# A change to a kernel

A Trainium2 kernel in raw Bass. Each change is traced through the code before it is run; then its result is given, and at the end why.

## The inputs

The reference program's inputs, by name, type and shape:

~~~text
x: float32 [4, 512, 128]
ctx_1024: float32 [4, 77, 128]
L0_xattn_Wq: float32 [128, 128]
L0_xattn_bq: float32 [128]
L0_xattn_Wk: float32 [128, 128]
L0_xattn_bk: float32 [128]
L0_xattn_Wv: float32 [128, 128]
L0_xattn_bv: float32 [128]
L0_xattn_Wo: float32 [128, 128]
L0_xattn_bo: float32 [128]
L0_ffn_w_router: float32 [8, 128]
L0_ffn_Wg: float32 [8, 256, 128]
L0_ffn_Wu: float32 [8, 256, 128]
L0_ffn_Wd: float32 [8, 128, 256]
L0_ffn_sg: float32 [256, 128]
L0_ffn_su: float32 [256, 128]
L0_ffn_sd: float32 [128, 256]
L1_attn_W_qkv: float32 [384, 128]
L1_xattn_ln_media_w: float32 [128]
L1_xattn_ln_media_b: float32 [128]
L1_xattn_ln_lat_w: float32 [128]
L1_xattn_ln_lat_b: float32 [128]
L1_xattn_Wq: float32 [128, 1024]
L1_xattn_bq: float32 [1024]
L1_xattn_Wkv: float32 [128, 2048]
L1_xattn_bkv: float32 [2048]
L1_xattn_Wout: float32 [1024, 128]
L1_xattn_bout: float32 [128]
L1_ffn_cn_w1: float32 [128, 128]
L1_ffn_cn_b1: float32 [128]
L1_ffn_cn_w2: float32 [128, 64]
L1_ffn_cn_b2: float32 [64]
L1_ffn_cn_w3: float32 [64, 32]
L1_ffn_cn_b3: float32 [32]
L1_ffn_cn_w4: float32 [32, 1]
L1_ffn_cn_b4: float32 [1]
L1_ffn_gc_w1: float32 [128, 64]
L1_ffn_gc_b1: float32 [64]
L1_ffn_gc_w2: float32 [64, 32]
L1_ffn_gc_b2: float32 [32]
L1_ffn_gc_w3: float32 [32, 1]
L1_ffn_gc_b3: float32 [1]
L1_ffn_adaptive_range: float32 [1]
~~~

## The kernel

This version passes the check below. Parts that the changes do not touch are left out, as marked.

~~~python
from contextlib import ExitStack
import concourse.bass as bass
from concourse import mybir
F32 = mybir.dt.float32
F32R = mybir.dt.float32r
U32 = mybir.dt.uint32
ACT = mybir.ActivationFunctionType
ALU = mybir.AluOpType
AX = mybir.AxisListType
P = 128
B, S, D = 4, 512, 128
NT = S // P
TILES = B * NT
CK = 77
NH = 16
DH = D // NH
DW = 64
INNER = NH * DW
NHP = NH // 2
PAIRS = B * NHP
KEYS = S + CK
KEYS_PAD = KEYS + 1
KB = (KEYS + P - 1) // P
E, HID = 8, 256
# ... lines 25 to 38 left out
LN_KEYS = ([("A", b) for b in range(B)] + [("media", 0)] + [("B", b) for b in range(B)]
           + [("C", b) for b in range(B)] + D_NORMS
           + [("E", b) for b in range(B)] + [("F", b) for b in range(B)])
LN = {key: n for n, key in enumerate(LN_KEYS)}
# ... lines 43 to 50 left out
        at = CK * h
# ... lines 52 to 89 left out
        for kind, b in between0(tt):
# ... lines 91 to 111 left out
        for kind, b in between0(tt):
# ... lines 113 to 128 left out
LA, LV = lane_a_tasks(), lane_v_tasks()
SLOTS = 2 * KB
STEPS = PAIRS
MAX_UNITS = {0: [0], 1: [1, 2], 2: [3, 4], 3: [5, 6], 4: [7], 5: [8, 9]}
OD_STEPS = {(0, 8): (1, 0), (0, 9): (1, 1), (2, 9): (2, 0), (3, 9): (2, 1), (5, 9): (3, 0), (6, 9): (3, 1)}
LAT_STEPS = {1: 1, 4: 2, 7: 3}
NORM_STEPS = {(p, slot): (i, b) for p, b in LAT_STEPS.items() for i, slot in enumerate((1, 3, 4, 6))}
def step_tasks(p):
    t = {}
    if p + 2 < PAIRS:
        t[0], t[3], t[5] = [("Q", p + 2)], [("K", p + 2)], [("Kt", p + 2)]
    if p + 1 < PAIRS:
        t[6] = [("c", p + 1)]
    b, hp = divmod(p, NHP)
    if b + 1 < B and hp >= NHP - KB:
        j = hp - (NHP - KB)
        t[2] = [("V", b + 1, 2 * j)]
        t[7] = [("V", b + 1, 2 * j + 1)]
    if b == 0 and hp < NHP - KB:
        for slot, j in ((2, 2 * hp), (7, 2 * hp + 1)):
            if j < KB:
                t[slot] = [("V", 0, 2 * j + 1)]
    if p:
        t[8] = [("oT", p - 1)]
    if b and hp == 0:
        t[9] = [("yE", b - 1)]
    for slot in range(8, SLOTS):
        if (p, slot) in OD_STEPS:
            t.setdefault(slot, []).append(("oD",) + OD_STEPS[p, slot])
    if p in LAT_STEPS:
        t.setdefault(9, []).append(("latT", LAT_STEPS[p]))
    return t
def splits(tasks, slot):
    now = [(key, 0) for key in tasks.get(slot, []) if key[0] in ("Q", "K", "Kt")]
    return ([(key, 1) for key in tasks.get(slot - 1, []) if key[0] in ("Q", "K")] + now
            + [(key, 1) for key, _ in now if key[0] == "Kt"])
PROLOGUE = ([("Q", 0), ("K", 0), ("Kt", 0), ("soft",), ("V", 0, 0), ("max", 0), ("max", 1), ("V", 0, 2), ("max", 2), ("max", 3),
             ("V", 0, 4), ("max", 4), ("max", 5), ("V", 0, 6), ("max", 6), ("max", 7), ("V", 0, 8), ("max", 8), ("max", 9),
             ("qT", 2), ("c", 0), ("kv", 2), ("Q", 1), ("qT", 3), ("K", 1), ("kv", 3), ("Kt", 1)])
EPILOGUE = [("oT", PAIRS - 1), ("yE", B - 1)]
def proj_tasks():
    t = [key for key in PROLOGUE if key[0] not in ("max", "soft", "qT")]
    for p in range(STEPS):
        for slot in range(SLOTS):
            t += step_tasks(p).get(slot, [])
    return {key: n for n, key in enumerate(t + EPILOGUE)}
PJ = proj_tasks()
def decoder(nc, x, ctx, wq0, bq0, wk0, bk0, wv0, bv0, wo0, bo0, w_router, w_g, w_u, w_d, s_g, s_u, s_d, w_qkv,
# ... lines 177 to 179 left out
    with es:
        def sb(name, shape, dt=F32):
            return es.enter_context(nc.sbuf_tensor(name, shape, dt))
        def sem(name):
            return es.enter_context(nc.semaphore(name))
# ... lines 185 to 187 left out
        XS = {"0": X_EVEN, "A": X_ODD, "B": X_EVEN, "C": X_ODD, "D": X_EVEN, "E": X_ODD}
        xt_at = nc.sbuf_base
        XT = sb("XT", [P, B, S])
# ... lines 191 to 198 left out
        MEDT = sb("MEDT", [P, B, KEYS_PAD - S])
        st = sb("st", [P, 2, NT, 6])
        mv = sb("mv", [P, len(LN), NT, 2])
        ve = sb("ve", [P, len(LN), NT])
        rs = sb("rs", [P, len(LN), NT])
# ... lines 204 to 210 left out
        iota = sb("iota", [P, E])
# ... lines 212 to 217 left out
        wrT = sb("wrT", [P, E])
        lnw = sb("lnw", [P, 4])
        wout1s = sb("wout1s", [P, INNER // P, D])
        b1s = sb("b1s", [P, 3, INNER // P])
# ... lines 222 to 236 left out
        lg = sb("lg", [P, B, NT, E])
        top = sb("top", [P, B, NT, E])
        topi = sb("topi", [P, B, NT, E], U32)
# ... lines 240 to 243 left out
        eq = sb("eq", [P, 2, NT, E])
        comb = sb("comb", [P, B, NT, E])
# ... lines 246 to 253 left out
        QA = [[sb(f"QA{r}{h}", [P, S], F32R) for h in range(2)] for r in range(3)]
        KA = [[sb(f"KA{r}{h}", [P, KEYS_PAD], F32R) for h in range(2)] for r in range(3)]
        QB = [[sb(f"QB{r}{h}", [P, S], F32R) for h in range(2)] for r in range(3)]
        KBt = [[sb(f"KB{r}{h}", [P, KEYS_PAD], F32R) for h in range(2)] for r in range(3)]
# ... lines 258 to 263 left out
        VXA = sb("VXA", [P, 2, KB, NH, DW + 1])
        NW = HB * EXPERTS * D
        vflat = VXA[:].rearrange("p a j h d -> p (a j h d)")
# ... lines 267 to 272 left out
        XHI = over("XHI", reg_at + 4 * (6400 - 2 * S), [P, 2, S])
        XLO = over("XLO", xt_at, [P, B, S])
        WQHI, WQLO = over("WQHI", big_at + 4 * 5184, [P, INNER]), over("WQLO", wq1_at, [P, INNER])
        MEDHI, MEDLO = over("MEDHI", big_at + 4 * 6208, [P, B, KEYS_PAD - S]), over("MEDLO", medt_at, [P, B, KEYS_PAD - S])
        WKVHI, WKVLO = over("WKVHI", big_at + 4 * 3072, [P, 2 * INNER]), over("WKVLO", reg_at + 4 * (6400 - 2 * INNER), [P, 2 * INNER])
        LATHI, LATLO = over("LATHI", x_odd_at, [P, B, S]), over("LATLO", xt_at, [P, B, S])
# ... lines 279 to 289 left out
        bv1b = BIG[:, 5120:5120 + NHP * P].rearrange("p (c n) -> p c n", c=NHP)
# ... lines 291 to 304 left out
        OT = REG[:, 0:NHP * S].rearrange("p (c n) -> p c n", c=NHP)
# ... lines 306 to 312 left out
        PS = es.enter_context(nc.psum_tensor("PS", [P, 8, 512], F32))
        def bank_a(n):
            return PS[:, 4 + n % 2, :]
        def bank_v(n):
            return PS[:, 6 + n % 2, :]
        x_in = [sem(f"x_in{b}") for b in range(B)]
        ctx_in, w0_in, moe_in, qkv_in, perc_in, cn_in, wkv_in = (sem(n) for n in ("ctx_in", "w0_in", "moe_in", "qkv_in", "perc_in", "cn_in", "wkv_in"))
        consts = sem("consts")
        a_full, a_free, v_full, v_free = (sem(n) for n in ("a_full", "a_free", "v_full", "v_free"))
        var_ready, rstd_ready, x_ready = sem("var_ready"), sem("rstd_ready"), sem("x_ready")
        dve_seq, act_seq = sem("dve_seq"), sem("act_seq")
        sq_ready, ss_ready, rn_ready, diag_ready = (sem(n) for n in ("sq_ready", "ss_ready", "rn_ready", "diag_ready"))
        dots_ready, sim_ready, exp_ready = sem("dots_ready"), sem("sim_ready"), sem("exp_ready")
        xr_ready = sem("xr_ready")
        wide_hi, wide_lo, lathi_ready, latlo_ready, med_ready = (sem(n) for n in ("wide_hi", "wide_lo", "lathi_ready", "latlo_ready", "med_ready"))
        uphi_ready, uplo_ready, xhi_ready, xlo_ready = (sem(n) for n in ("uphi_ready", "uplo_ready", "xhi_ready", "xlo_ready"))
        vbd_in, bv1_ready, setup_done = (sem(n) for n in ("vbd_in", "bv1_ready", "setup_done"))
        s0_ready, s0_sub, p0_ready = (sem(n) for n in ("s0_ready", "s0_sub", "p0_ready"))
        dl_ready, etop_ready = sem("dl_ready"), sem("etop_ready")
# ... lines 332 to 338 stand in the diff
        gs_ready, coef_ready, state_ready, out_sem = (sem(n) for n in ("gs_ready", "coef_ready", "state_ready", "out_sem"))
        block = es.enter_context(nc.Block())
        N_W0, N_MOE, N_QKV, N_PERC, N_CN = 16 * 8, 16 * 6, 16 * 2, 16 * 10, 16 * 15
        WIDE = ([(wq1s[:, 512 * n:512 * n + 512], WQHI[:, 512 * n:512 * n + 512], WQLO[:, 512 * n:512 * n + 512]) for n in range(2)]
                + [(MEDT[:], MEDHI[:], MEDLO[:])]
                + [(wkv1s[:, 512 * n:512 * n + 512], WKVHI[:, 512 * n:512 * n + 512], WKVLO[:, 512 * n:512 * n + 512]) for n in range(4)])
        N_CONST = 20
        N_VBD = 16 * len(value_pieces())
        N_POOL = 23
        N_E_OPERANDS = 20
        def xtile(k, b):
            return XS[k][:, NT * b:NT * b + NT, :]
        @block.sync
        def _(sp):
            for b in range(B):
                sp.dma_start(XS["0"][:, NT * b:NT * b + NT, :], x[b].rearrange("(t p) d -> p t d", p=P)).then_inc(x_in[b], 16)
            sp.dma_start(ctx_sb[:], ctx.rearrange("b k d -> k b d")).then_inc(ctx_in, 16)
            for dst, src in ((wq0s, wq0), (wk0s, wk0), (wv0s, wv0), (wo0s, wo0)):
                sp.dma_start(dst[:], src).then_inc(w0_in, 16)
            for n, src in enumerate((bq0, bk0, bv0)):
                sp.dma_start(b0s[:, n:n + 1], src.rearrange("(p a) -> p a", a=1)).then_inc(w0_in, 16)
            sp.dma_start(bo0s[:], bo0.partition_broadcast(P)).then_inc(w0_in, 16)
            ne = HB * E * P
            for dst, src, shared in ((wgT, w_g, s_g), (wuT, w_u, s_u), (wdT, w_d, s_d)):
                flat = dst.rearrange("p k d -> p (k d)")
                sp.dma_start(flat[:, 0:ne], src).then_inc(moe_in, 16)
# ... lines 365 to 367 left out
            for n, src in enumerate((med_w, med_b, lat_w, lat_b)):
                sp.dma_start(lnw[:, n:n + 1], src.rearrange("(p a) -> p a", a=1)).then_inc(perc_in, 16)
            sp.dma_start(wq1s[:], wq1).then_inc(perc_in, 16)
            sp.dma_start(wout1s[:], wout1).then_inc(perc_in, 16)
            sp.dma_start(b1s[:, 0, :], bq1).then_inc(perc_in, 16)
            sp.dma_start(b1s[:, 1, :], bkv1[:, 0:NHP]).then_inc(perc_in, 16)
            sp.dma_start(b1s[:, 2, :], bkv1[:, NHP:2 * NHP]).then_inc(perc_in, 16)
            sp.dma_start(bout1s[:], bout1.partition_broadcast(P)).then_inc(perc_in, 16)
            sp.wait_ge(consts, N_CONST)
            for dst, src in ((cn1, cw1), (cn2, cw2), (cn3, cw3), (gn1, gw1), (gn2, gw2)):
                sp.dma_start(dst[0:src.shape[0], 0:src.shape[1]], src).then_inc(cn_in, 16)
            sp.dma_start(w4col[:, 0:1], cw4).then_inc(cn_in, 16)
            sp.dma_start(w4col[:, 1:2], gw3).then_inc(cn_in, 16)
            for n, src in enumerate((cb1_, cb2_, cb3_)):
                sp.dma_start(cnb[0:src.shape[0], n:n + 1], src.rearrange("(p a) -> p a", a=1)).then_inc(cn_in, 16)
            sp.dma_start(cnb[:, 3:4], cb4_.partition_broadcast(P)).then_inc(cn_in, 16)
            for n, src in enumerate((gb1, gb2)):
                sp.dma_start(gnb[0:src.shape[0], n:n + 1], src.rearrange("(p a) -> p a", a=1)).then_inc(cn_in, 16)
            sp.dma_start(gnb[:, 2:3], gb3.partition_broadcast(P)).then_inc(cn_in, 16)
            sp.dma_start(ar1[:], arange.partition_broadcast(P)).then_inc(cn_in, 16)
            sp.wait_ge(v_free, LV["v0",] + 1)
# ... lines 389 to 393 left out
            for p in range(PAIRS):
                r = p % 3
                sp.wait_ge(pj_free, PJ["c", p] + 1)
                for h in range(2):
                    row = DW * (1 - h)
                    sp.dma_start(QB[r][h][row:row + 1, :].bitcast(F32).rearrange("a (t n) -> a t n", t=NT),
                                 crow[NT * h:NT * h + NT, p % 2, :]).then_inc(c_in[r], 16)
            for b in range(B):
                sp.wait_ge(x_ready, LN["F", b] + 1)
# ... lines 403 to 405 left out
        def _(pool):
# ... lines 407 to 417 left out
            pool.iota(topi[:, 0, 0, :], pattern=[[1, E]], base=0, channel_multiplier=0).then_inc(consts, 1)
# ... lines 419 to 431 left out
            def settled(ins):
                setup[0] += 1
                ins.then_inc(setup_done, 1)
                pool.wait_ge(setup_done, setup[0])
            def last_layers():
                pool.wait_ge(cn_in, N_CN)
                settled(pool.tensor_copy(cn4[0:32, :], w4col[:, 0:1].broadcast_to([32, P])))
                settled(pool.tensor_copy(gn3[:], w4col[:, 1:2].broadcast_to([32, P])))
            def rstd(key):
                n = LN[key]
                rows = CK if key[0] == "media" else P
                pool.wait_ge(var_ready, n + 1)
                pool.tensor_tensor(rs[0:rows, n, :], ve[0:rows, n, :], half_neg[0:rows, 0:NT], ALU.pow).then_inc(rstd_ready, 1)
# ... lines 445 to 448 left out
            settled(pool.tensor_copy(bv0b[:], b0s[:, 2:3].broadcast_to([P, P])))
            for r in range(3):
                for h in range(2):
                    lo = DW * (1 - h)
                    settled(pool.memset(QB[r][h][lo:lo + DW, :].bitcast(F32), 0.0))
                    settled(pool.memset(KBt[r][h][lo:lo + DW, :].bitcast(F32), 0.0))
            for r in range(3):
                for h in range(2):
                    lo = DW * (1 - h)
                    settled(pool.memset(KBt[r][h][lo:lo + 1, :].bitcast(F32), 1.0))
            for b in range(B):
                rstd(("A", b))
            rstd(("media", 0))
            pool.wait_ge(v_free, LV["cb0",] + 1)
            def residual0(b):
                pool.wait_ge(a_full, LA["xT", "B", b] + 1)
                pool.tensor_tensor(xtile("A", b), xtile("A", b), CB0[:].unsqueeze(1).broadcast_to([P, NT, D]), ALU.add).then_inc(xr_ready, 1)
            for b in range(B - 1):
                residual0(b)
            def split_x(b):
                pool.wait_ge(xhi_ready, b + 1)
                pool.wait_ge(v_full, LV["router", b] + 1)
                pool.tensor_tensor(XLO[:, b, :], XT[:, b, :], XHI[:, b % 2, :].bitcast(F32), ALU.subtract).then_inc(xlo_ready, 1)
            def split_w(e):
                pool.wait_ge(uphi_ready, e + 1)
                blocks = slice(HB * e, HB * e + HB)
# ... lines 475 to 480 left out
            def split_lat(b):
                pool.wait_ge(lathi_ready, b + 1)
                pool.tensor_tensor(LATLO[:, b, :], LATT[:, b, :], LATHI[:, b, :].bitcast(F32), ALU.subtract).then_inc(latlo_ready, 1)
            rstd(("B", 0))
# ... lines 485 to 488 left out
            rstd(("B", 1))
# ... lines 490 to 492 left out
            rstd(("B", 2))
            rstd(("B", 3))
            def invert(b):
                pool.wait_ge(ssq_ready, b + 1)
                pool.tensor_tensor(SSQ[b], SSQ[b], half_neg[:, 0:1].broadcast_to([P, NSQ]), ALU.pow).then_inc(pow_ready, 1)
            pool.memset(VXv[:, :, :, D:D + 1], 1.0).then_inc(vx_ones, 1)
            for b in range(B):
                rstd(("C", b))
                if b < 2:
                    split_x(b + 2)
                if b < B - 1:
                    invert(b)
                if b == 0:
                    for n in range(3):
                        split_wide(n)
            split_wide(3)
            split_wide(4)
            rstd(("D", 0))
            rstd(("lat", 0))
            split_lat(0)
            split_wide(5)
# ... lines 514 to 533 stand in the diff
        @block.scalar
        def _(act):
            def evac(key, dst, rows=P, cols=512, func=ACT.Copy, shape=None, **kw):
                n = LA[key]
                act.wait_ge(a_full, n + 1)
                src = bank_a(n)[0:rows, 0:cols]
                if shape:
                    src = src.rearrange(shape[0], **shape[1])
                act.activation(dst, src, func, **kw).then_inc(a_free, 1)
            act.wait_ge(consts, N_CONST)
            for b in range(B):
                act.wait_ge(x_in[b], 16)
                for t in range(NT):
                    tt = NT * b + t
                    act.activation(BIG[:, 2048 + 128 * tt:2048 + 128 * tt + 128], XS["0"][:, tt, :], ACT.Square,
                                   accum_out=ss[:, tt:tt + 1]).then_inc(sq_ready, 1)
            for b in range(B):
                evac(("xT", "A", b), XT[:, b, :])
            for b in range(B):
# ... lines 553 to 561 left out
            def queries0(b):
                evac(("qT0", b), QT0[:, b, :], func=ACT.Identity, bias=b0s[:, 0:1])
# ... lines 564 to 575 left out
            def split_w(e):
                if e == 0:
                    act.wait_ge(moe_in, N_MOE)
                blocks = slice(HB * e, HB * e + HB)
# ... lines 580 to 582 left out
            for tt in range(TILES):
                if tt >= 2:
                    act.wait_ge(v_full, LV["pv0", tt - 2] + 1)
# ... lines 586 to 595 left out
                for kind, b in between0(tt):
                    if kind == "cT":
                        evac(("cT", b), C0T[:, b, :])
                    elif kind == "x":
                        input0(b)
                    elif kind == "q":
                        queries0(b)
                    elif kind == "media":
                        act.wait_ge(perc_in, N_PERC)
                        evac(("mediaT",), MEDT[:, :, 0:CK], cols=B * CK, shape=("p (b k) -> p b k", {"k": CK}),
                             func=ACT.Identity, scale=lnw[:, 0:1], bias=lnw[:, 1:2])
                        act.wait_ge(a_free, LA["mediaT",] + 1)
                        act.activation(MEDT[:, :, CK:CK + 1], MEDT[:, :, CK - 1:CK], ACT.Copy).then_inc(med_ready, 1)
                    elif kind == "xC":
# ... lines 610 to 630 left out
            for n in range(B * EXPERTS * HB):
# ... lines 632 to 634 left out
                act.activation(SG[:, n % 4, :], PS[:, n % 2, :], ACT.Silu).then_inc(silu_ready, 1)
# ... lines 636 to 645 left out
                if n == HB * EXPERTS + 2:
                    act.wait_ge(v_full, LV["cb1",] + 1)
# ... lines 648 to 659 left out
            def soft_ln(b):
                act.wait_ge(spe_ready, 2 * b + 2)
                act.activation(QD[:, b], QD[:, b], ACT.Ln, bias=ones[:, 0:1])
                act.activation(KD[:, b], KD[:, b], ACT.Ln, bias=ones[:, 0:1]).then_inc(sp_ready, 1)
            def latents(b):
                evac(("latT", b), LATT[:, b, :], func=ACT.Identity, scale=lnw[:, 2:3], bias=lnw[:, 3:4])
# ... lines 666 to 670 left out
                soft_ln(b)
            last = B - 1
            evac(("qT", 0), QTD[:, 0, :])
            evac(("qT", 1), QTD[:, 1, :])
            act.wait_ge(v_full, LV["down", B - 1, E] + 1)
            act.wait_ge(wkv_in, 16)
            split_wide(3)
            split_wide(4)
            evac(("xT", "D", last), XT[:, last, :])
            qkv(last)
            act.wait_ge(ssq_ready, B)
            act.activation(SSQ[last], SSQ[last], ACT.Ln, scale=LN_SCALE).then_inc(act_seq, 1)
            act.wait_ge(act_seq, 1)
            act.activation(SSQ[last], SSQ[last], ACT.Exp, scale=-0.5, bias=lnb[:]).then_inc(lnorm_ready, 1)
            split_wide(5)
            split_wide(6)
            latents(0)
            def hi(key, h):
# ... lines 689 to 706 stand in the diff
            for key in PROLOGUE:
                if key[0] in ("Q", "K", "Kt"):
                    for h in range(2):
                        hi(key, h)
                elif key[0] == "soft":
                    for b in range(2, B):
                        soft_exp(b)
                    for b in range(2, B):
                        soft_ln(b)
                elif key[0] == "qT":
                    evac(key, QTD[:, key[1], :])
            for p in range(STEPS):
                tasks = step_tasks(p)
                for slot in range(SLOTS):
                    g = SLOTS * p + slot
                    j = slot % KB
                    rows = min(P, KEYS - P * j)
                    act.wait_ge(sw_ready, g + 1)
                    if g >= 4:
                        act.wait_ge(pv_ready, g - 3)
                    act.activation(PX[0:rows, g % 4, :], PS[0:rows, g % 2, :], ACT.Exp, scale=SCALE_W).then_inc(pw_ready, 1)
                    for key, h in splits(tasks, slot):
                        hi(key, h)
                    if slot == 1 and p - 1 in LAT_STEPS:
                        lat_lead(LAT_STEPS[p - 1])
# ... lines 732 to 735 left out
            global_layers = ((gact1[:], 64, ACT.Gelu, 1.0 / S, gnb[0:64, 0:1]), (gact2[:], 32, ACT.Gelu, 1.0, gnb[0:32, 1:2]),
# ... lines 737 to 739 left out
            for c, group, layer in [(c, group, layer) for c in range(CYCLES) for group in coupling_groups(c) for layer in range(4)]:
                dst, func, scale, bias = layers[layer]
                for b in group:
# ... lines 743 to 746 left out
                    evac(("cn", c, layer, b), dst[:, b, :], func=func, scale=scale, bias=bias)
                if c == 0 and layer < 3:
                    if layer == 2:
                        act.wait_ge(coef_ready, 1)
                    gdst, rows, func, scale, bias = global_layers[layer]
                    evac(("gn", layer), gdst, rows=rows, cols=B, func=func, scale=scale, bias=bias)
        @block.vector
        def _(dve):
# ... lines 755 to 759 left out
            def norm_stats(key, src, rows=P):
                n = LN[key]
                for t in range(NT):
                    ins = dve.bn_stats(out=st[0:rows, n % 2, t, :], in_=src[0:rows, t, :])
# ... lines 764 to 768 left out
            def norm_apply(key, src, dst, rows=P):
                n = LN[key]
                dve.wait_ge(rstd_ready, n + 1)
                for t in range(NT):
                    ins = dve.tensor_scalar(dst[0:rows, t, :], src[0:rows, t, :], mv[0:rows, n, t, 0:1], rs[0:rows, n, t:t + 1],
# ... lines 774 to 779 left out
            for b in range(B):
                dve.wait_ge(sq_ready, NT * (b + 1))
                cols = slice(NT * b, NT * b + NT)
# ... lines 783 to 787 left out
            def sims(b):
                for j in range(NT):
# ... lines 790 to 794 left out
                    if b >= 2:
                        dve.wait_ge(v_full, LV["oA", b - 2] + 1)
                    dve.tensor_tensor(EX[:, b % 2, j, :], PS[:, j, :], GX[:, n % 2, :], ALU.mult).then_inc(sim_ready, 1)
            def out_a(b):
                n = LV["oA", b]
                cols = slice(NT * b, NT * b + NT)
# ... lines 801 to 806 left out
                ins.then_inc(v_free, 1)
                dve.wait_ge(v_free, n + 1)
                link(dve.tensor_tensor(Y[:, b], Y[:, b], xtile("0", b), ALU.add))
                norm_stats(("A", b), Y[:, b])
            def context0():
                n = LV["k0",]
# ... lines 813 to 817 left out
                ins.then_inc(v_free, 1)
                n = LV["v0",]
                dve.wait_ge(v_full, n + 1)
                dve.tensor_copy(v0x[:, :, :, 0:DH], bank_v(n)[0:CK, :].rearrange("p (b h d) -> p b h d", b=B, h=NH)).then_inc(v_free, 1)
                n = LV["cb0",]
                dve.wait_ge(v_full, n + 1)
                dve.tensor_tensor(CB0[:], bank_v(n)[:, 0:D], bo0s[:], ALU.add).then_inc(v_free, 1)
# ... lines 825 to 836 left out
            def max_sub(tt):
                r = tt % 2
                dve.wait_ge(s0_ready, tt + 1)
                scores = PS[:, 0:HG, 0:HPG * CK].rearrange("p a (h k) -> p a h k", k=CK)
# ... lines 841 to 846 left out
            def y_b(b):
                n = LV["yB", b]
                dve.wait_ge(v_full, n + 1)
                dve.wait_ge(xr_ready, b + 1)
                dve.tensor_tensor(Y[:, b], bank_v(n).rearrange("p (t d) -> p t d", t=NT), xtile("A", b), ALU.add).then_inc(v_free, 1)
                dve.wait_ge(v_free, n + 1)
                norm_stats(("B", b), Y[:, b])
            def divide0(tt):
                b, t = divmod(tt, NT)
                n = LV["pv0", tt]
# ... lines 857 to 859 left out
                dve.tensor_tensor(C0[:, b, t, :].rearrange("p (h d) -> p h d", h=NH), o[:, :, 0:DH],
                                  r0[:, tt % 2, :].unsqueeze(2).broadcast_to([P, NH, DH]), ALU.mult).then_inc(v_free, 1)
            def route(b):
                n = LV["router", b]
                dve.wait_ge(v_full, n + 1)
                dve.tensor_copy(lg[:, b].rearrange("p t e -> p (t e)"), bank_v(n)[:, 0:NT * E]).then_inc(v_free, 1)
                dve.wait_ge(v_free, n + 1)
# ... lines 867 to 874 left out
            def combine(b):
# ... lines 876 to 879 left out
                for i in range(2):
                    ins = dve.tensor_tensor(eq[:, i], iota[:].unsqueeze(1).broadcast_to([P, NT, E]),
                                            topf[:, b, :, i].unsqueeze(2).broadcast_to([P, NT, E]), ALU.is_equal)
                link(ins)
                for i in range(2):
                    ins = dve.tensor_tensor(eq[:, i], eq[:, i], wtop[:, b, i, :].unsqueeze(2).broadcast_to([P, NT, E]), ALU.mult)
# ... lines 886 to 888 left out
            for tt in range(TILES):
# ... lines 890 to 894 left out
                    norm_apply(("B", tt // NT - 1), Y[:, tt // NT - 1], xtile("B", tt // NT - 1))
                for kind, b in between0(tt):
                    if kind == "y":
                        y_b(b)
                    elif kind == "route":
# ... lines 900 to 904 left out
            def gate(n):
# ... lines 906 to 908 left out
                if e_all >= 3:
                    dve.wait_ge(v_full, LV["down", (e_all - 3) // EXPERTS, (e_all - 3) % EXPERTS] + 1)
                dve.tensor_tensor(HX[:, e_all % 3, k, :], PS[:, 2 + n % 2, :], SG[:, n % 4, :], ALU.mult).then_inc(h_ready, 1)
# ... lines 912 to 924 left out
            def accumulate(e_all):
                b, e = divmod(e_all, EXPERTS)
                n = LV["down", b, e]
                dve.wait_ge(v_full, n + 1)
                if e == E:
                    dve.tensor_tensor(Y[:, b], bank_v(n).rearrange("p (t d) -> p t d", t=NT), Y[:, b], ALU.add).then_inc(v_free, 1)
                else:
# ... lines 932 to 934 left out
                    ins.then_inc(v_free, 1)
                dve.wait_ge(v_free, n + 1)
                if e == E:
# ... lines 938 to 945 left out
            for e_all in range(B * EXPERTS):
# ... lines 947 to 954 left out
                if e_all == 0:
                    norm_apply(("B", B - 1), Y[:, B - 1], xtile("B", B - 1))
                    combine(B - 2)
                    dve.wait_ge(perc_in, N_PERC)
                    dve.tensor_copy(bv1b, b1s[:, 2, :].unsqueeze(2).broadcast_to([P, NHP, P])).then_inc(bv1_ready, 1)
# ... lines 960 to 962 left out
                if e_all == BIAS_ROW:
                    n = LV["cb1",]
                    dve.wait_ge(v_full, n + 1)
                    dve.tensor_tensor(CB1[:], bank_v(n)[:, 0:D], bout1s[:], ALU.add).then_inc(v_free, 1)
            def gather_kv(b, kv, freed, n):
                dve.tensor_tensor(KVB[:, b, 0:D].rearrange("p (h d) -> p h d", h=NH), kv[:, 0:D].rearrange("p (h d) -> p h d", h=NH),
                                  hmask_s[:].unsqueeze(2).broadcast_to([P, NH, DH]), ALU.mult)
                dve.tensor_scalar_add(kse[:, b:b + 1], kv[:, D:D + 1], KSUM_EPS).then_inc(freed, 1)
# ... lines 971 to 984 left out
                    norm_apply(key, Y[:, b], xtile("D", b))
                else:
                    norm_apply(key, xtile("D", b), LAT[:, b])
            def latent_norm(i, b):
# ... lines 989 to 991 left out
                elif i == 1:
                    apply_d(("D", b))
                elif i == 2:
                    dve.wait_ge(x_ready, LN["D", b] + 1)
                    norm_stats(("lat", b), xtile("D", b))
                else:
                    apply_d(("lat", b))
            for b in range(2):
                n = LV["kv", b]
                dve.wait_ge(v_full, n + 1)
                gather_kv(b, bank_v(n), v_free, n)
            for h in range(2):
                n = LV["oD", 0, h]
                dve.wait_ge(v_full, n + 1)
                quotient_d(0, h, bank_v(n)).then_inc(v_free, 1)
                dve.wait_ge(v_free, n + 1)
            latent_norm(0, 0)
            sum_squares(B - 1)
            latent_norm(1, 0)
            latent_norm(2, 0)
            scale_qk(B - 1)
            latent_norm(3, 0)
            def lo(key, h):
# ... lines 1015 to 1021 stand in the diff
                elif kind == "K":
                    lead, dst, width, bias = KA[r][h][rows, 0:S], KBt[r][h][rows, 0:S], S, b1s[rows, 1, hp:hp + 1]
                else:
                    width = KEYS_PAD - S
                    lead, dst, bias = KA[r][h][rows, S:KEYS_PAD], KBt[r][h][rows, S:KEYS_PAD], b1s[rows, 1, hp:hp + 1]
                ins = dve.scalar_tensor_tensor(dst, PS[rows, 6 + n % 2, 0:width], bias, lead.bitcast(F32), ALU.add, ALU.subtract)
                if h == 1:
                    ins.then_inc(pj_free, 1)
            def value(key):
                _, b, u = key
                n = PJ[key]
                j, half = divmod(u, 2)
                rows = min(P, KEYS - P * j)
                if b < 2 and u == 0:
                    dve.wait_ge(setup_done, N_E_OPERANDS + b)
                dve.wait_ge(pj_full, n + 1)
                dve.tensor_copy(VXA[0:rows, b % 2, j, 8 * half:8 * half + 8, 0:DW],
                                PS[0:rows, 6 + n % 2, :].rearrange("p (h d) -> p h d", h=8)).then_inc(pj_free, 1)
            def c_rows(key):
                p = key[1]
                n = PJ[key]
                dve.wait_ge(pj_full, n + 1)
                if p >= 2:
                    dve.wait_ge(c_in[(p - 2) % 3], 32 * ((p - 2) // 3 + 1))
                dve.tensor_scalar_mul(crow[:, p % 2, :], PS[0:2 * NT, 6 + n % 2, 0:P], -1.0).then_inc(pj_free, 1)
            def task(key):
                kind = key[0]
                n = PJ[key]
                if kind == "V":
                    value(key)
                elif kind == "c":
                    c_rows(key)
                elif kind == "kv":
                    dve.wait_ge(pj_full, n + 1)
                    gather_kv(key[1], PS[:, 6 + n % 2, :], pj_free, n)
                elif kind == "oD":
                    _, b, h = key
                    dve.wait_ge(pj_full, n + 1)
                    quotient_d(b, h, PS[:, 6 + n % 2, :]).then_inc(pj_free, 1)
                    dve.wait_ge(pj_free, n + 1)
                elif kind == "latT":
                    dve.wait_ge(pj_full, n + 1)
                    dve.tensor_scalar(LATT[:, key[1], :], PS[:, 6 + n % 2, :], lnw[:, 2:3], lnw[:, 3:4], ALU.mult, ALU.add).then_inc(pj_free, 1)
                elif kind == "oT":
                    dve.wait_ge(pj_full, n + 1)
                    dve.tensor_copy(OT[:, key[1] % NHP, :], PS[:, 6 + n % 2, :]).then_inc(pj_free, 1)
                else:
                    b = key[1]
                    dve.wait_ge(pj_full, n + 1)
                    dve.wait_ge(xr_ready, B + b + 1)
                    dve.tensor_tensor(Y[:, b], PS[:, 6 + n % 2, :].rearrange("p (t d) -> p t d", t=NT), xtile("D", b), ALU.add).then_inc(pj_free, 1)
            def maxima(p, u):
# ... lines 1074 to 1076 left out
                if m < NT:
                    dve.tensor_reduce(mxm[:, p % 2, h, m:m + 1], PS[:, 2 + g % 2, :], AX.X, ALU.max).then_inc(mu_free, 1)
                else:
                    dve.tensor_reduce(mxt[:, p % 2, h, :], PS[:, 2 + g % 2, 0:NT * (KEYS_PAD - S)].rearrange("p (t k) -> p t k", t=NT),
# ... lines 1081 to 1083 left out
            def head_out(head):
                p, h = divmod(head, 2)
                b = p // NHP
                o = PS[:, 4 + head % 2, 0:NT * (DW + 1)].rearrange("p (t d) -> p t d", t=NT)
                dve.wait_ge(pv_ready, KB * (head + 1))
                link(dve.reciprocal(rden[:, head % 2, :], o[:, :, DW]))
                if p >= 2:
                    dve.wait_ge(pj_full, PJ["oT", p - 2] + 1)
                dve.tensor_tensor(CT[:, p % 2, :, DW * h:DW * h + DW], o[:, :, 0:DW],
                                  rden[:, head % 2, :].unsqueeze(2).broadcast_to([P, NT, DW]), ALU.mult).then_inc(on_ready, 1)
            for key in PROLOGUE:
                if key[0] == "max":
                    maxima(0, key[1])
                elif key[0] in ("Q", "K", "Kt"):
                    for h in range(2):
                        lo(key, h)
                elif key[0] in ("soft", "qT"):
# ... lines 1101 to 1103 left out
            for p in range(STEPS):
                tasks = step_tasks(p)
                for slot in range(SLOTS):
                    if p + 1 < PAIRS:
                        for u in MAX_UNITS.get(slot, []):
                            maxima(p + 1, u)
                    if slot == 0 and p:
                        head_out(2 * p - 1)
                    if slot == KB:
                        head_out(2 * p)
                    for key, h in splits(tasks, slot - 1):
                        lo(key, h)
                    if (p, slot) in NORM_STEPS:
                        latent_norm(*NORM_STEPS[p, slot])
                    if p % NHP == 1 and p > 1:
                        b = p // NHP - 1
                        if slot == 7:
                            dve.wait_ge(pj_free, PJ["yE", b] + 1)
                            norm_stats(("E", b), Y[:, b])
                        elif slot == 8:
                            norm_apply(("E", b), Y[:, b], xtile("E", b))
                    for key in tasks.get(slot, []):
                        if key[0] not in ("Q", "K", "Kt"):
# ... lines 1127 to 1134 left out
            dve.wait_ge(pj_free, PJ["yE", B - 1] + 1)
            norm_stats(("E", B - 1), Y[:, B - 1])
            norm_apply(("E", B - 1), Y[:, B - 1], xtile("E", B - 1))
# ... lines 1138 to 1143 left out
            def back(b):
                n = LV["back", b]
                dve.wait_ge(v_full, n + 1)
                dve.tensor_tensor(Y[:, b], bank_v(n).rearrange("p (t d) -> p t d", t=NT), xtile("E", b), ALU.add).then_inc(v_free, 1)
                dve.wait_ge(v_free, n + 1)
# ... lines 1149 to 1151 left out
            for c in range(CYCLES):
                for b in range(B):
# ... lines 1154 to 1158 left out
                    n = LV["twist", c, b]
                    dve.wait_ge(v_full, n + 1)
                    dve.tensor_tensor(CP[:, b, :], CP[:, b, :], bank_v(n), ALU.mult).then_inc(v_free, 1)
                    dve.wait_ge(v_free, n + 1)
# ... lines 1163 to 1167 left out
        def _(pe):
# ... lines 1169 to 1173 left out
            def lane_v(key, emit):
                n = LV[key]
                if n >= 2:
                    pe.wait_ge(v_free, n - 1)
                emit(bank_v(n)).then_inc(v_full, 1)
            def mm(dst, lhsT, rhs, start=True, stop=True, **kw):
                return pe.matmul(dst, lhsT, rhs, start=start, stop=stop, **kw)
            def product(dst, a_hi, a_lo, b_hi, b_lo):
                mm(dst, a_hi, b_hi, stop=False)
                mm(dst, a_hi, b_lo, start=False, stop=False)
                return mm(dst, a_lo, b_hi, start=False)
            def transposes(srcs, rows=P):
                def emit(bank):
                    for n, src in enumerate(srcs):
                        ins = pe.transpose(bank[0:src.shape[1], rows * n:rows * n + rows], src, ident[0:rows, 0:rows])
# ... lines 1189 to 1196 left out
            def dots(b):
# ... lines 1198 to 1200 left out
                for j in range(NT):
                    if b:
                        pe.wait_ge(sim_ready, NT * (b - 1) + j + 1)
                    mm(PS[:, j, :], XT[:, b, P * j:P * j + P], XT[:, b, :]).then_inc(dots_ready, 1)
# ... lines 1205 to 1232 left out
            def input0(b):
                pe.wait_ge(x_ready, LN["A", b] + 1)
# ... lines 1235 to 1238 left out
            def input_c(b):
                pe.wait_ge(x_ready, LN["B", b] + 1)
                lane_a(("xT", "C", b), transposes(tiles_of(xtile("B", b))))
            def route(b):
                pe.wait_ge(a_free, LA["xT", "C", b] + 1)
                pe.wait_ge(qkv_in, N_QKV)
                def router(bank):
                    for t in range(NT):
                        ins = mm(bank[:, E * t:E * t + E], XT[:, b, P * t:P * t + P], wrT[:])
                    return ins
                lane_v(("router", b), router)
            def scores0(tt):
# ... lines 1251 to 1254 left out
                else:
                    pe.wait_ge(v_free, LV["k0",] + 1)
                for g in range(HG):
                    rows = slice(P // HG * g, P // HG * (g + 1))
                    ins = mm(PS[:, g, 0:HPG * CK], QT0[rows, b, P * t:P * t + P], KBD[rows, b].rearrange("p h k -> p (h k)"))
# ... lines 1260 to 1276 left out
            def c_t(b):
                pe.wait_ge(v_free, LV["pv0", NT * b + NT - 1] + 1)
# ... lines 1279 to 1289 left out
            for tt in range(TILES):
# ... lines 1291 to 1295 left out
                for kind, b in between0(tt):
                    if kind == "cT":
                        c_t(b)
                    elif kind == "x":
                        input0(b)
                    elif kind == "q":
                        queries0(b)
                    elif kind == "y":
                        y_b(b)
                    elif kind == "media":
                        pe.wait_ge(x_ready, LN["media", 0] + 1)
                        lane_a(("mediaT",), transposes([ctxn[:, b, :] for b in range(B)], rows=CK))
                    elif kind == "xC":
                        input_c(b)
                    elif kind == "route":
# ... lines 1311 to 1315 left out
            def up(e_all):
# ... lines 1317 to 1322 left out
                for k in range(HB):
# ... lines 1324 to 1326 left out
                    product(PS[:, n % 2, :], UPHI[:, 0, HB * e + k, :], UPLO[:, 0, HB * e + k, :], *parts).then_inc(g_ready, 1)
                    if n >= 2:
                        pe.wait_ge(h_ready, n - 1)
                    product(PS[:, 2 + n % 2, :], UPHI[:, 1, HB * e + k, :], UPLO[:, 1, HB * e + k, :], *parts).then_inc(u_ready, 1)
# ... lines 1331 to 1340 left out
            def bias_row():
                pe.wait_ge(bv1_ready, 1)
                pe.wait_ge(perc_in, N_PERC)
                def emit(bank):
                    for c in range(NHP):
                        ins = mm(bank[:, 0:D], bv1b[:, c, :], wout1s[:, c, :], start=c == 0, stop=c == NHP - 1)
                    return ins
                lane_v(("cb1",), emit)
            def input_d(b):
                pe.wait_ge(x_ready, LN["C", b] + 1)
# ... lines 1351 to 1380 left out
            def latents(b):
                pe.wait_ge(x_ready, LN["lat", b] + 1)
# ... lines 1383 to 1388 left out
            for b in range(2):
                turn_q(b)
                lane_v(("kv", b), lambda bank: sum_kv(b, bank))
# ... lines 1392 to 1398 left out
            pe.wait_ge(v_free, LV["oD", 0, 1] + 1)
            pe.wait_ge(silu_ready, B * EXPERTS * HB)
            pe.wait_ge(wide_lo, 5)
            def s_wide(p, slot):
                g = SLOTS * p + slot
                h, j = divmod(slot, KB)
# ... lines 1405 to 1408 left out
                if slot == 0:
# ... lines 1410 to 1412 left out
                dst = PS[0:rows, g % 2, :]
                mm(dst, KA[r][h][:, P * j:P * j + rows], QA[r][h][:], stop=False)
                mm(dst, KBt[r][h][:, P * j:P * j + rows], QB[r][h][:], start=False).then_inc(sw_ready, 1)
            def pv(g):
                p, slot = divmod(g, SLOTS)
                h, j = divmod(slot, KB)
                b, hp = divmod(p, NHP)
                head = 2 * p + h
                rows = min(P, KEYS - P * j)
                pe.wait_ge(pw_ready, g + 1)
                if j == 0 and head >= 2:
                    pe.wait_ge(on_ready, head - 1)
                if j == 0 and hp == 0 and h == 0:
                    pe.wait_ge(pj_free, PJ["V", b, 2 * KB - (1 if b else 2)] + 1)
                if j == 0 and h == 0 and p == NHP // 2:
                    pe.wait_ge(pj_free, PJ["V", 0, 2 * KB - 1] + 1)
                for t in range(NT):
                    ins = mm(PS[:, 4 + head % 2, (DW + 1) * t:(DW + 1) * (t + 1)], PX[0:rows, g % 4, P * t:P * t + P],
                             VXA[0:rows, b % 2, j, 2 * hp + h, :], start=j == 0 and t == 0, stop=j == KB - 1, skip_group_check=True)
                ins.then_inc(pv_ready, 1)
            def max_unit(p, u):
# ... lines 1434 to 1440 stand in the diff
                if m < NT:
                    mm(PS[:, 2 + g % 2, :], QA[r][h][:, P * m:P * m + P], KA[r][h][:, 0:S]).then_inc(mu_full, 1)
                else:
                    w = KEYS_PAD - S
                    for t in range(NT):
                        ins = mm(PS[:, 2 + g % 2, w * t:w * t + w], QA[r][h][:, P * t:P * t + P], KA[r][h][:, S:KEYS_PAD])
                    ins.then_inc(mu_full, 1)
            def task(key):
                n = PJ[key]
                if n >= 2:
                    pe.wait_ge(pj_free, n - 1)
                bank = PS[:, 6 + n % 2, :]
                kind = key[0]
                if kind in ("Q", "K", "Kt"):
                    b, hp = divmod(key[1], NHP)
                    pe.wait_ge(latlo_ready, b + 1)
                    cols = slice(P * hp, P * hp + P)
                    if kind == "Q":
                        ins = product(bank, WQHI[:, cols], WQLO[:, cols], LATHI[:, b, :], LATLO[:, b, :])
                    elif kind == "K":
                        ins = product(bank, WKVHI[:, cols], WKVLO[:, cols], LATHI[:, b, :], LATLO[:, b, :])
                    else:
                        ins = product(bank[:, 0:KEYS_PAD - S], WKVHI[:, cols], WKVLO[:, cols], MEDHI[:, b, :], MEDLO[:, b, :])
                elif kind == "V":
                    _, b, u = key
                    pe.wait_ge(latlo_ready, b + 1)
                    pe.wait_ge(wide_lo, 7)
                    j, half = divmod(u, 2)
                    cols = slice(INNER + 512 * half, INNER + 512 * half + 512)
# ... lines 1470 to 1472 left out
                elif kind == "kv":
                    ins = sum_kv(key[1], bank)
                elif kind == "oD":
# ... lines 1476 to 1479 left out
                elif kind == "latT":
                    b = key[1]
                    pe.wait_ge(x_ready, LN["lat", b] + 1)
                    for t in range(NT):
                        ins = pe.transpose(bank[:, P * t:P * t + P], LAT[:, b, t, :], ident[:])
                elif kind == "c":
# ... lines 1486 to 1488 left out
                elif kind == "oT":
# ... lines 1490 to 1493 left out
                else:
                    b = key[1]
                    pe.wait_ge(pj_free, PJ["oT", NHP * b + NHP - 1] + 1)
                    for t in range(NT):
                        for c in range(NHP):
                            ins = mm(bank[:, P * t:P * t + P], OT[:, c, P * t:P * t + P], wout1s[:, c, :], start=c == 0, stop=c == NHP - 1)
                ins.then_inc(pj_full, 1)
            for key in PROLOGUE:
                if key[0] == "max":
                    max_unit(0, key[1])
                elif key[0] == "soft":
                    continue
                elif key[0] == "qT":
# ... lines 1507 to 1509 left out
            for p in range(STEPS):
                tasks = step_tasks(p)
                for slot in range(SLOTS):
                    s_wide(p, slot)
                    if p + 1 < PAIRS:
                        for u in MAX_UNITS.get(slot, []):
                            max_unit(p + 1, u)
                    if SLOTS * p + slot:
                        pv(SLOTS * p + slot - 1)
                    for key in tasks.get(slot, []):
                        task(key)
            pv(SLOTS * STEPS - 1)
            task(EPILOGUE[0])
            def input_f(b):
                pe.wait_ge(x_ready, LN["E", b] + 1)
                lane_a(("xT", "F", b), transposes(tiles_of(xtile("E", b))))
# ... lines 1526 to 1536 left out
            for c, group, layer in [(c, group, layer) for c in range(CYCLES) for group in coupling_groups(c) for layer in range(4)]:
                w, src = layers[layer]
                if c == 0 and layer == 3:
                    pe.wait_ge(pj_free, len(PJ))
                for b in group:
# ... lines 1542 to 1544 left out
                    elif c == 0 and layer == 0:
# ... lines 1546 to 1550 left out
                    lane_a(("cn", c, layer, b), lambda bank: mm(bank, w[:], src[:, b, :]))
# ... lines 1552 to 1571 left out
def kernel(**inputs):
# ... lines 1573 to 1593 left out
    args.append(nc.dram_tensor("out", (B, S, D), F32, kind="ExternalOutput").ap())
# ... lines 1595 to 1597 left out
~~~

## The check

Each version is built for the chip and then run in the instruction-level simulator with its race detector on. The run must end, and the outputs must be finite and agree with the reference within bounds. A version can fail by a data race, a semaphore race, a deadlock, NaN or inf, wrong values, a read of memory that it has not written, or a refusal by the build. The simulator fills memory that was never written with NaN and refuses most reads of bytes that still belong to an earlier tile. The race detector takes semaphore waits and drains, with what follows from them, as order. Queue order serves between TensorE's matmuls and transposes, except in the row-tile case below; on another engine it does not order a compute instruction's write after an earlier compute instruction's read, whatever the distance. It also counts as data races, when nothing orders them, two engines on one PSUM bank and 32-partition quadrant, reads included; two matmuls from different row tiles of one tiling mode into one bank and quadrant; and two Pool instructions in which different Q7 cores both read or both write the same 16 partitions, the cores being counted from each operand's start partition. A wait on an engine's compute instruction covers its earlier compute instructions. Most reads of SBUF or PSUM bytes last written under another tensor's name are refused, padding included.

## Change 1, to the kernel above

~~~diff
--- before.py
+++ after.py
@@ -332,7 +332,7 @@
         g_ready, u_ready, silu_ready, h_ready = (sem(n) for n in ("g_ready", "u_ready", "silu_ready", "h_ready"))
         vx_ones, sqq_ready, ssq_ready, lnorm_ready, pow_ready, qkn_ready, spe_ready, sp_ready, kvb_ready = (
             sem(n) for n in ("vx_ones", "sqq_ready", "ssq_ready", "lnorm_ready", "pow_ready", "qkn_ready", "spe_ready", "sp_ready", "kvb_ready"))
-        pj_full, pj_free, hi_ready = (sem(n) for n in ("pj_full", "pj_free", "hi_ready"))
+        pj_full, pj_free, hi_ready, twin_ready = (sem(n) for n in ("pj_full", "pj_free", "hi_ready", "twin_ready"))
         mu_full, mu_free, cm_ready = (sem(n) for n in ("mu_full", "mu_free", "cm_ready"))
         c_in = [sem(f"c_in{r}") for r in range(3)]
         sw_ready, pw_ready, pv_ready, on_ready = (sem(n) for n in ("sw_ready", "pw_ready", "pv_ready", "on_ready"))
@@ -514,20 +514,47 @@
             split_wide(6)
             pool.wait_ge(v_full, LV["down", B - 1, E] + 1)
             settled(pool.memset(VXA[:, 0, :, :, DW:DW + 1], 1.0))
-            pool.wait_ge(pj_full, PJ["kv", B - 1] + 1)
-            settled(pool.memset(VXA[:, 1, :, :, DW:DW + 1], 1.0))
-            pool.wait_ge(v_free, LV["cb1",] + 1)
-            for b in range(B):
-                if b:
-                    rstd(("D", b))
-                    rstd(("lat", b))
-                    split_lat(b)
+            def twins(key):
+                kind, p = key
+                r = p % 3
+                for h in range(2):
+                    own, other = slice(DW * h, DW * h + DW), slice(DW * (1 - h), DW * (1 - h) + DW)
+                    pool.wait_ge(hi_ready, 6 * p + {"Q": 0, "K": 2, "Kt": 4}[kind] + h + 1)
+                    if kind == "Q":
+                        dst, src = QB[r][h][own, :], QA[r][h][own, :]
+                    elif kind == "K":
+                        dst, src = KA[r][h][other, 0:S], KA[r][h][own, 0:S]
+                    else:
+                        dst, src = KA[r][h][other, S:KEYS_PAD], KA[r][h][own, S:KEYS_PAD]
+                    pool.tensor_copy(dst, src.bitcast(F32)).then_inc(twin_ready, 1)
+            def residual1(b):
                 pool.wait_ge(x_ready, LN["lat", b] + 1)
                 pool.tensor_tensor(xtile("D", b), xtile("D", b), CB1[:].unsqueeze(1).broadcast_to([P, NT, D]), ALU.add).then_inc(xr_ready, 1)
+            for key in PROLOGUE:
+                if key[0] in ("Q", "K", "Kt"):
+                    twins(key)
+                elif key == ("kv", B - 1):
+                    pool.wait_ge(pj_full, PJ["kv", B - 1] + 1)
+                    settled(pool.memset(VXA[:, 1, :, :, DW:DW + 1], 1.0))
+            pool.wait_ge(v_free, LV["cb1",] + 1)
+            residual1(0)
+            for p in range(STEPS):
+                for slot in range(SLOTS):
+                    for key in step_tasks(p).get(slot, []):
+                        if key[0] in ("Q", "K", "Kt"):
+                            twins(key)
+                    if p in LAT_STEPS:
+                        if slot == 1:
+                            rstd(("D", LAT_STEPS[p]))
+                        elif slot == 4:
+                            rstd(("lat", LAT_STEPS[p]))
+                        elif slot == 8:
+                            residual1(LAT_STEPS[p])
+                    if p - 1 in LAT_STEPS and slot == 2:
+                        split_lat(LAT_STEPS[p - 1])
+                    if p % NHP == 1 and p > 1 and slot == 7:
+                        rstd(("E", p // NHP - 1))
             last_layers()
-            for p in range(STEPS):
-                if p % NHP == 1 and p > 1:
-                    rstd(("E", p // NHP - 1))
             rstd(("E", B - 1))
             for b in range(B):
                 rstd(("F", b))
@@ -689,18 +716,17 @@
                 kind, p = key
                 r, hp = p % 3, p % NHP
                 n = PJ[key]
-                own, other = slice(DW * h, DW * h + DW), slice(DW * (1 - h), DW * (1 - h) + DW)
+                own = slice(DW * h, DW * h + DW)
                 act.wait_ge(pj_full, n + 1)
                 if p >= 3 and kind == "Q" and h == 0:
                     act.wait_ge(sw_ready, SLOTS * (p - 2))
                 if kind == "Q":
-                    dsts, width, bias = (QA[r][h][own, :], QB[r][h][own, :]), S, b1s[own, 0, hp:hp + 1]
+                    dst, width, bias = QA[r][h][own, :], S, b1s[own, 0, hp:hp + 1]
                 elif kind == "K":
-                    dsts, width, bias = (KA[r][h][own, 0:S], KA[r][h][other, 0:S]), S, b1s[own, 1, hp:hp + 1]
+                    dst, width, bias = KA[r][h][own, 0:S], S, b1s[own, 1, hp:hp + 1]
                 else:
-                    dsts, width, bias = (KA[r][h][own, S:KEYS_PAD], KA[r][h][other, S:KEYS_PAD]), KEYS_PAD - S, b1s[own, 1, hp:hp + 1]
-                for dst in dsts:
-                    act.activation(dst, PS[own, 6 + n % 2, 0:width], ACT.Identity, bias=bias).then_inc(hi_ready, 1)
+                    dst, width, bias = KA[r][h][own, S:KEYS_PAD], KEYS_PAD - S, b1s[own, 1, hp:hp + 1]
+                act.activation(dst, PS[own, 6 + n % 2, 0:width], ACT.Identity, bias=bias).then_inc(hi_ready, 1)
             def lat_lead(b):
                 act.wait_ge(pj_free, PJ["latT", b] + 1)
                 act.activation(LATHI[:, b, :], LATT[:, b, :], ACT.Copy).then_inc(lathi_ready, 1)
@@ -1015,7 +1041,7 @@
                 kind, p = key
                 r, hp = p % 3, p % NHP
                 n = PJ[key]
-                dve.wait_ge(hi_ready, 12 * p + {"Q": 0, "K": 4, "Kt": 8}[kind] + 2 * h + 2)
+                dve.wait_ge(hi_ready, 6 * p + {"Q": 0, "K": 2, "Kt": 4}[kind] + h + 1)
                 rows, other = slice(DW * h, DW * h + DW), slice(DW * (1 - h), DW * (1 - h) + DW)
                 if kind == "Q":
                     lead, dst, width, bias = QA[r][h][rows, :], QA[r][h][other, :], S, b1s[rows, 0, hp:hp + 1]
@@ -1434,7 +1460,7 @@
                 h, m = divmod(u, 5)
                 g, r = 10 * p + u, p % 3
                 if u == 0:
-                    pe.wait_ge(hi_ready, 12 * (p + 1))
+                    pe.wait_ge(twin_ready, 6 * (p + 1))
                     pe.wait_ge(pj_free, PJ["Kt", p] + 1)
                 if g >= 2:
                     pe.wait_ge(mu_free, g - 1)
~~~

### Trace

1. Hunks in order.
- Hunk 1: adds semaphore `twin_ready`.
- Hunk 2 (Pool): adds `twins` (copies QA own→QB own, KA own→KA other; waits `hi_ready`, increments `twin_ready`). Moves the `VXA[:, 1]` memset into a PROLOGUE walk. Spreads `rstd` D/lat/E, `residual1` and `split_lat` over the step loop. Moves `last_layers()` after it.
- Hunk 3 (ACT `hi`): one activation per head instead of two; `hi_ready` gains 6 per pair.
- Hunk 4 (DVE `lo`): the `hi_ready` threshold becomes `6p + {0,2,4} + h + 1`.
- Hunk 5 (PE `max_unit`): waits `twin_ready >= 6(p+1)` instead of `hi_ready >= 12(p+1)`.

2. `hi_ready` counts. In the prologue ACT issues Q h0, Q h1, K h0, K h1, Kt h0, Kt h1 for pairs 0 and 1, giving values 1..12. In step p, `splits` gives (Q,0) at slot 0, (Q,1) at 1, (K,0) at 3, (K,1) at 4, and (Kt,0),(Kt,1) at 5, all for pair p+2. Pair 2: Q h0 is 13 = 12+0+0+1, Kt h1 is 18 = 12+4+1+1. Pair 31: last value 192 = 186+4+1+1. ACT is the sole incrementer, and the DVE and Pool formulas both match this order.

3. `twin_ready` counts. Pool issues twins in the order Q, K, Kt per pair, two each. PE's wait of 6(p+1) is 6 for pair 0, 18 for pair 2 and 192 for pair 31. Pool's total is 12 + 30·6 = 192, so the last wait is reachable.

4. Do PE reads follow the twins? `max_unit` reads KA over all 128 partitions after `twin_ready`, and QA's lo half after `pj_free >= PJ["Kt",p]+1`. `s_wide(p)` reads QB own. For p=0, `max_unit(0,0)` in the prologue precedes it on PE; for p≥1, `max_unit(p,0)` at step p−1, slot 0 precedes it. The `twin_ready` wait covers both.

5. Write-after-read on buffer r = p%3. Twins for pair p overwrite QB/KA last read by `s_wide(p−3)`. Each twin waits `hi_ready` of pair p, which follows `act.wait_ge(sw_ready, SLOTS * (p - 2))`. For p=3 that is 10, all of pair 0's `s_wide`, and the earlier `max_unit(0,·)` reads are covered with it. The order passes through the semaphore chain.

6. DVE `lo` against the twins. For Q, DVE reads QA rows and writes QA other; Pool reads QA own and writes QB own. For K, DVE reads KA rows and writes KBt rows; Pool writes KA other. The bytes written are disjoint. The `c` DMA writes `QB[r][h][row]` with `row = DW*(1-h)`, the other half, so it does not meet the twin's write. PSUM readers: `lo(key,h)` still waits for ACT's read of the same quadrants.

7. Does the interleaving deadlock? Step 1 (`LAT_STEPS[1] = 1`), Pool order: twins Q3, `rstd(D,1)` at slot 1, twins K3 at slot 3, `rstd(lat,1)` at slot 4, twins Kt3 at slot 5, `residual1(1)` at slot 8.
- DVE needs rstd D at slot 3 (`latent_norm(1)`). Pool has only Q3 h1 ahead of it, which needs ACT slot 1; that does not depend on DVE slot 3.
- DVE needs rstd lat at slot 6. Pool has K3 h1 ahead, needing ACT slot 4 and PE's K task at slot 3, which waits `pj_free` for earlier DVE slots only.
- `split_lat(1)` at step 2, slot 2 needs `lat_lead` at ACT step 2, slot 1. PE first needs `latlo_ready >= 2` at ("V",1,0), step 3, slot 2.
- `rstd(E,0)` at step 9, slot 7 follows Kt11 at slot 5; DVE applies it at slot 8.
- `residual1(0)` waits on `x_ready` of lat 0, set before DVE's prologue.
No cycle forms. `rstd_ready` order is D1, lat1, D2, lat2, D3, lat3 (steps 1, 4, 7), then E0 at step 9, as before. `xr_ready` order is b = 0..3.

8. `setup_done`. `value` waits 20 + b. The `VXA[:, 0]` memset precedes the twins, and the `VXA[:, 1]` memset is still the next `settled` call. `last_layers` still follows both, so the counts are unchanged. It now runs after the steps; the wait of its consumers is in lines left out.

9. First reads. The twin reads `QA[r][h][own]` or `KA[r][h][own]`, written by ACT under the same name just before the awaited increment. Kt width is 590−512 = 78, written in full by `hi`. The source is an F32 bitcast, the destination F32R, both SBUF, starting at partition 0 or 64, 64 partitions long. On a Pool write into an F32R tile, the Trainium skill does not say.

10. Neighbours on Pool. Inside `twins` the only wait is `pool.wait_ge(hi_ready, ...)`. No line has Pool wait on `twin_ready`, and the copies are not `settled`. The Trainium skill's page "GPSIMD Engine Reference" states that consecutive Pool instructions are no barrier between Q7 cores. The check counts as a race, when nothing orders them, two Pool instructions in which different cores both read or both write the same 16 partitions, with cores counted from each operand's start partition. Assignments:
- Q h0: reads 0–63 from start 0, writes 0–63 from start 0. Q h1: reads and writes 64–127 from start 64.
- K h0: reads 0–63, writes 64–127 from start 64. K h1: reads 64–127, writes 0–63.
Each operand counted from its own start puts core k on partitions 16k.. (start 0) or 64+16k.. (start 64). Among twins alone, a given 16-partition group always has the same core.

11. Do full-width Pool instructions sit unordered beside a twin? An operand starting at partition 0 with 128 rows gives partitions 64–79 to core 4, while a twin operand starting at 64 gives them to core 0.
- Before the first twin: `settled(pool.memset(VXA[:, 0 ...]))` waits for completion, which covers all earlier Pool work.
- Kt0 h0 writes `KA[0][0][64:128]` (core 0 on 64–79). Next comes the ("kv",3) memset of `VXA[:, 1, ...]`, 128 partitions (core 4 on 64–79). Its only wait is `pj_full >= PJ["kv",3]+1`. PE reaches kv 3 after `max_unit(0,0)`'s `twin_ready >= 6`, so pair 0 is ordered.
- PROLOGUE order is `("Q",1), ("qT",3), ("K",1), ("kv",3)`. Twins Q1 and K1 (values 7..10) precede the memset on Pool. PE first waits `twin_ready >= 12` at step 0, after kv 3. Q1 h1 writes QB 64–127 and K1 h0 writes KA 64–127 with cores 0–3, while the memset writes partitions 64–127 with cores 4–7. Nothing orders them: both write the same 16 partitions from different cores.

12. Further instances. `residual1(0)` reads and writes 128 partitions right after Kt1's twins, waiting only on `v_free` and `x_ready`, both satisfied long before. `rstd(("D",1))` follows Q3 h1 with only `var_ready`, whose DVE source has no chain from that twin. The pattern repeats at steps 4, 7, 9, 17 and 25.

13. Weighing. Counts, PE ordering and the deadlock trace close. The unordered pairs of start-64 twins and full-width Pool instructions fall under the core rule on every schedule, since no semaphore links them; the earliest is the `VXA[:, 1]` memset against twins Q1/K1. A refusal of the F32R Pool output is possible but unsupported by the printed lines. The forecast is a data race between Pool instructions.

Verdict before the run: it fails with a data race (chance of passing: 22 in 100).

### Result

The version failed with a data race.

~~~text
RaceCondition: Serialization hazard (Pool instruction with Q7 core 0 writing SBUF partitions 64-79 then Pool instruction with Q7 core 4 writing SBUF partitions 64-79): the earlier instruction is Pool instruction #102 and engine Pool is only synchronized with Pool instructions through #99 when the current instruction issues; two Q7 cores both reading, or both writing, the same 16 SBUF partitions at the same time can corrupt data and hang the Pool engine (seen on trn2 hardware). Make the Pool engine wait for the earlier instruction's completion before it issues the current one.
Earlier instruction:
I-439 :  PL TensorCopy wait:S[hi_ready]>=9 out=[dt.float32r@KA10_set+37760:[[590, 64], [1, 512]]] in=[dt.float32@KA10_set:[[590, 64], [1, 512]]]  update:S[twin_ready]++1
Current instruction:
I-443 :  PL Memset wait:S[pj_full]>=13 out=[dt.float32@VXA_set+5264:[[10400, 128], [65, 80]]] mode=Const constant=1065353216  update:S[setup_done]++1
~~~

## Trying a fix

Step 11 found this: #102, twin K1 h0 into `KA10`, uses core 0 on 64-79; the `VXA[:, 1]` memset uses core 4, with Pool synchronized only through #99. Completion waits must close both directions, so `rstd`, `split_lat` and `residual1`, which precede later twins, need them too.

~~~diff
--- before.py
+++ after.py
@@ -443,4 +443,5 @@
                 pool.wait_ge(var_ready, n + 1)
                 pool.tensor_tensor(rs[0:rows, n, :], ve[0:rows, n, :], half_neg[0:rows, 0:NT], ALU.pow).then_inc(rstd_ready, 1)
+                pool.wait_ge(rstd_ready, n + 1)
             for b in range(B):
                 pool.wait_ge(ss_ready, b + 1)
@@ -482,4 +483,5 @@
                 pool.wait_ge(lathi_ready, b + 1)
                 pool.tensor_tensor(LATLO[:, b, :], LATT[:, b, :], LATHI[:, b, :].bitcast(F32), ALU.subtract).then_inc(latlo_ready, 1)
+                pool.wait_ge(latlo_ready, b + 1)
             rstd(("B", 0))
             for e in range(4):
@@ -528,7 +530,9 @@
                         dst, src = KA[r][h][other, S:KEYS_PAD], KA[r][h][own, S:KEYS_PAD]
                     pool.tensor_copy(dst, src.bitcast(F32)).then_inc(twin_ready, 1)
+                pool.wait_ge(twin_ready, 6 * p + {"Q": 2, "K": 4, "Kt": 6}[kind])
             def residual1(b):
                 pool.wait_ge(x_ready, LN["lat", b] + 1)
                 pool.tensor_tensor(xtile("D", b), xtile("D", b), CB1[:].unsqueeze(1).broadcast_to([P, NT, D]), ALU.add).then_inc(xr_ready, 1)
+                pool.wait_ge(xr_ready, B + b + 1)
             for key in PROLOGUE:
                 if key[0] in ("Q", "K", "Kt"):
~~~

Each pair of twins now completes before a full-width Pool instruction issues, and each full-width one in the step loop completes before the next twin. The twin counts end at 192; the other three match the counts that DVE or PE already awaits. Pool waits only for its own issued work, so no cycle is added. The risk left is a second fault hidden by the early stop, likely around the moved `last_layers()`. Chance of passing: 83 in 100.

The patched version passed the check.

The run confirms that the four added waits clear the reported race and that none of them deadlocks; the patched version was not run on a chip. The patch cures the fault. The wait in `rstd` also binds the calls before the first twin and after the loop, where no twin adjoins, so it adds order there. So does the wait in `twins` where only another pair of twins follows, as K0 follows Q0. Pool can no longer issue past an unfinished pair of twins. No run tested a wait alone, so only the set is proven.

## Why change 1 failed

The message and the check give the rule: two unordered Pool instructions may not both read, or both write, the same 16 partitions from different Q7 cores, counted from each operand's start partition. Here both write. Before the change this memset followed a `settled` memset, and the earlier start-64 memsets were `settled`. The tensors differ and so do the bytes, yet the message reports corruption and hangs seen on trn2. The Trainium skill's page "GPSIMD Engine Reference" agrees that Pool order is no barrier between cores.

The trace in hindsight. Step 11 decided it, on the rule set out in step 10. One phrase there is false: "Next comes the ("kv",3) memset" after Kt0 h0. Five twins, values 6 to 10, lie between; the following bullet corrects the order.

Step 12's unordered neighbours, `residual1(0)` and `rstd` directly after twins, were not reported by the run that failed, which stopped at the earlier pair. In the patched version the `twin_ready` wait precedes them. Step 9's doubt is settled for the build, which accepted the float32r Pool output. Step 8 left the consumers of `last_layers` to left-out lines. The patched version keeps the same placement and `setup_done` counts and ran to the end, which supports steps 7 and 8 in the simulator.

To carry over. When a change puts Pool instructions whose operands start at different partitions near each other, count the cores from each operand's start. Where different cores of two instructions both read, or both write, the same 16 partitions, check that the later one is ordered after the earlier one's completion, by a wait or an explicit drain of Pool's own or through another engine. Check it whichever of the two comes first, and even where the tensors differ.
